# A change to a kernel

A Trainium2 kernel in raw Bass for eight cores. Each change is traced through the code before it is run; then its result is given, and at the end why.

## The inputs

From the reference program:

~~~python
kernel_name = 'mk_adj_resnorm_d2_adj_256_c4acf1'
~~~

The reference program's inputs, by name, type and shape, before any split over the cores:

~~~text
x: float32 [128, 128, 256]
adj: float32 [128, 128, 128]
L0_gnn_w_se: float32 [3, 256]
L0_gnn_b_se: float32 [3]
L0_gnn_conv1_w: float32 [256, 256, 1]
L0_gnn_bn1_g: float32 [256]
L0_gnn_bn1_b: float32 [256]
L0_gnn_bn1_m: float32 [256]
L0_gnn_bn1_v: float32 [256]
L0_gnn_conv2_w: float32 [256, 256, 17]
L0_gnn_bn2_g: float32 [256]
L0_gnn_bn2_b: float32 [256]
L0_gnn_bn2_m: float32 [256]
L0_gnn_bn2_v: float32 [256]
L0_gnn_w_msg: float32 [256, 256]
L0_gnn_b_msg: float32 [256]
L0_gnn_w_ih: float32 [768, 512]
L0_gnn_b_ih: float32 [768]
L0_gnn_w_hh: float32 [768, 256]
L0_gnn_b_hh: float32 [768]
L1_gnn_weight: float32 [256, 256]
L1_gnn_bias: float32 [256]
~~~

## The kernel

This version passes the check below. Parts that the changes do not touch are left out, as marked.

~~~python
from collections import namedtuple
from contextlib import ExitStack
import concourse.bass as bass
from concourse import mybir
F32 = mybir.dt.float32
F32R = mybir.dt.float32r
ALU = mybir.AluOpType
ACT = mybir.ActivationFunctionType
CORES = 8
BATCH = 128
P = 128
KT = 2
D = KT * P
GB = 4
# ... lines 15 to 22 left out
NODE_WINDOWS = P // OUTS
WINDOW = OUTS + TAPS - 1
FREQS = WINDOW // 2
FREQ_ROWS = 2 * FREQS
ROWS = P
WINDOWS = NODE_WINDOWS * FREQ_ROWS // ROWS
# ... lines 29 to 46 left out
def wait(engine, semaphore, count):
    if not isinstance(count, int) or count > 0:
        engine.wait_ge(semaphore, count)
def rounded_parts(engine, chain, high, low, value):
    sem, n = chain
    engine.tensor_copy(high, value).then_inc(sem, 1)
    engine.wait_ge(sem, n + 1)
    engine.tensor_tensor(low, value, high.bitcast(F32), ALU.subtract).then_inc(sem, 1)
# ... lines 55 to 78 left out
def layer_tensors(nc):
# ... lines 80 to 82 left out
    plans = (
# ... lines 84 to 90 left out
        {WEIGHTS_FREE: tuple((f"{name}_{part}", shape, F32R) for name, shape in
                             (("w_msg", [P, KT, D]), ("w_1", [P, KT, D]), ("inv", [ROWS, WINDOWS, P]))
                             for part in ("high", "low")),
# ... lines 94 to 109 left out
    for name, shape in (("w_msg_raw", [P, KT, D]), ("w_hh_raw", [P, KT, 3 * D]), ("w_ih_raw", [P, 2 * KT, 3 * D]),
                        ("inv_raw", [ROWS, WINDOWS, P]), ("mean_matrix", [P, P])):
# ... lines 112 to 116 left out
RowsStage = namedtuple("RowsStage", "sync gpsimd scalar vector tensor spectrum sums s_f s_s s_tm s_th s_tl")
def transform_rows_and_taps(nc, *tensors):
    FIRST_STAGE["tensors"] = tensors
def rows_and_taps(nc, ctx, banks, xT, conv1_wT, bn1, identity, row_dft, taps, tap_dft, weights, spectra, w_seT, se_bias, s_nodes):
# ... lines 121 to 124 left out
    def sem(name):
        return ctx.enter_context(nc.semaphore("tr_" + name))
    w_raw = sb("conv1_raw", [P, KT, W_OUT])
    w = [sb(f"conv1_{part}", [P, KT, W_OUT], F32R) for part in ("high", "low")]
    x = [sb(f"x_{i}", [P, KT, 2 * P]) for i in range(2)]
    xp = [[sb(f"x_{part}_{i}", [P, KT, 2 * P], F32R) for part in ("high", "low")] for i in range(2)]
# ... lines 131 to 138 left out
    hp = [[sb(f"h_{part}_{i}", [P, 2, D], F32R, lower) for part in ("high", "low")] for i in range(2)]
    dft_raw = sb("row_dft_raw", [P, COLS // 2], memory=lower)
    dft = [sb(f"row_dft_{part}", [P, COLS // 2], F32R, lower) for part in ("high", "low")]
# ... lines 142 to 172 left out
    def spectrum(act, q, k):
        act.wait_ge(s_f, KT * q + k + 1)
        act.activation(spectra[:, k, :, bass.ts(q, 2 * NODE_WINDOWS)].rearrange("p r (b w) -> p b r w", b=2),
                       sums(k), ACT.Copy).then_inc(s_s, 1)
# ... lines 177 to 180 left out
    def sync(sp):
        def load_x(q):
            if q >= 2:
                sp.wait_ge(s_xl, q - 1)
            cols = slice((q % 2) * 2 * P, (q % 2 + 1) * 2 * P)
            sp.dma_start(x[q % 2][:], xT[q // 2][:, :, cols].rearrange("k p c -> p k c")).then_inc(s_x[q % 2], 16)
        def load_taps(q, first=0):
            if q >= 2:
                sp.wait_ge(s_tm, groups(q - 2)[-1] + 1)
            sp.dma_start(taps_in[q % 2][:, first:len(groups(q))], taps[:, groups(q)[first]:groups(q)[-1] + 1]).then_inc(s_taps[q % 2], 16)
        sp.dma_start(tdft[:], tap_dft).then_inc(s_tdft, 16)
        sp.dma_start(taps_in[0][:, 0:OFIRST], taps[:, 0:OFIRST]).then_inc(s_taps_first, 16)
        sp.dma_start(bn[:, 0:4], bn1).then_inc(s_bn_in, 16)
        sp.dma_start(ident[:], identity).then_inc(s_ident, 16)
        sp.dma_start(w_raw[:, :, 0:D], conv1_wT).then_inc(s_w_in, 16)
        sp.wait_ge(s_pool, 5)
        sp.dma_start(w_raw[:, :, D:D + SE], w_seT.rearrange("(k p) m -> p k m", p=P)[:, :, 0:SE]).then_inc(s_w_in, 16)
        for row in (0, 32):
            sp.dma_start(se_raw[row:row + 1, 0:SE], se_bias[0:SE].rearrange("s o -> o s")).then_inc(s_se_in, 16)
        load_taps(0, OFIRST)
        load_x(0)
        sp.dma_start(dft_raw[:], row_dft).then_inc(s_dft, 16)
# ... lines 203 to 207 left out
    def gpsimd(pool):
# ... lines 209 to 215 left out
        for n, (to, of, other, op) in enumerate(((3, 3, 4, ALU.add), (3, 3, 5, ALU.pow), (0, 0, 3, ALU.mult),
                                                 (2, 2, 0, ALU.mult), (1, 1, 2, ALU.subtract))):
            pool.tensor_tensor(bn[:, to], bn[:, of], bn[:, other], op).then_inc(s_bn, 1)
            pool.wait_ge(s_bn, n + 1)
        for q in range(PAIRS):
            pool.wait_ge(s_xh, q + 1)
            pool.tensor_tensor(xp[q % 2][1][:], x[q % 2][:], xp[q % 2][0][:].bitcast(F32), ALU.subtract).then_inc(s_xl, 1)
    def scalar(act):
        def x_high(q):
# ... lines 225 to 227 left out
            act.activation(xp[q % 2][0][:], x[q % 2][:], ACT.Copy).then_inc(s_xh, 1)
        def taps_high(of):
            for g in of:
                act.wait_ge(s_tm, g + 1)
                act.activation(weights_of(0, g), transformed(g), ACT.Copy).then_inc(s_th, 1)
# ... lines 233 to 243 left out
        for q in range(PAIRS):
# ... lines 245 to 249 left out
            if q + 1 < PAIRS:
                for k in range(KT):
                    spectrum(act, q, k)
    def vector(dve):
        def taps_low(of):
            for g in of:
                dve.wait_ge(s_th, g + 1)
                dve.tensor_tensor(weights_of(1, g), transformed(g), weights_of(0, g).bitcast(F32), ALU.subtract).then_inc(s_tl, 1)
# ... lines 258 to 274 left out
        dve.tensor_tensor(bias[32:64, 0:D], b_bank[32:64, D:2 * D], bias[32:64, 0:D].bitcast(F32), ALU.subtract).then_inc(s_w, 1)
        dve.tensor_tensor(bias[32:64, D:W_OUT], se_raw[32:64, :], bias[32:64, D:W_OUT].bitcast(F32), ALU.subtract).then_inc(s_w, 1)
# ... lines 277 to 285 left out
        def h_low(q):
            for b in range(2 * q, 2 * q + 2):
                dve.wait_ge(s_hh, b + 1)
                dve.tensor_copy(s_nodes[:, b, :], c_banks[b % 3][:, D:W_OUT])
                dve.scalar_tensor_tensor(hp[q % 2][1][:, b % 2, :], c_banks[b % 3][:, 0:D], 0.0,
                                         hp[q % 2][0][:, b % 2, :].bitcast(F32), ALU.max, ALU.subtract).then_inc(s_hl, 1)
# ... lines 292 to 296 left out
    def tensor(pe):
        def conv1(q):
            i = q % 2
            pe.wait_ge(s_xl, q + 1)
            for b in range(2):
                wait(pe, s_hl, 2 * q + b - 2)
# ... lines 303 to 309 left out
        def taps_of(q, of):
            for g in of:
                wait(pe, s_tl, g - TAP_BANKS + 1)
                for k in range(KT):
                    rows = slice(k * FREQ_ROWS, (k + 1) * FREQ_ROWS)
                    mm = nc.tensor.matmul(transformed(g)[:, rows], taps_in[q % 2][:, g - groups(q)[0], k * P:(k + 1) * P],
                                          tdft[:], start=True, stop=True)
                mm.then_inc(s_tm, 1)
        def dft_of(q):
# ... lines 319 to 322 left out
            for k in range(KT):
                if q >= 1:
                    pe.wait_ge(s_s, KT * (q - 1) + k + 1)
                for b in range(2):
                    for n, (l, r) in enumerate(((0, 0), (0, 1), (1, 0))):
                        mm = nc.tensor.matmul(f_banks[k][:, b * D:(b + 1) * D],
                                              hp[i][l][:, b, k * P:(k + 1) * P], dft[r][:], start=n == 0, stop=n == 2)
                mm.then_inc(s_f, 1)
        pe.wait_ge(s_pool, 3)
        for _ in range(WARM_UP):
# ... lines 333 to 337 left out
        for n in range(2 * KT):
            mm = nc.tensor.matmul(b_bank[:, n * P:(n + 1) * P], all_ones[:], diag[:, n * P:(n + 1) * P], start=True, stop=True)
        mm.then_inc(s_bc, 1)
# ... lines 341 to 350 left out
    return RowsStage(sync, gpsimd, scalar, vector, tensor, spectrum, sums, s_f, s_s, s_tm, s_th, s_tl)
def products_and_layers(nc, weights, spectra, ready, work_space, free, xT, adjT, sources, products_f, out):
    with ExitStack() as ctx:
# ... lines 354 to 356 left out
        def sem(name):
            return ctx.enter_context(nc.semaphore("gl_" + name))
        def bank(name):
            return ctx.enter_context(nc.psum_tensor("gl_" + name, [P, COLS], F32))
        def pair(name, shape):
            return [sb(f"{name}_{part}", shape, F32R) for part in ("high", "low")]
        hf_both = [work_space(f"hf_{part}", [P, KT, 4, P], F32R) for part in ("high", "low")]
# ... lines 364 to 367 left out
        s_high, s_low, s_square = (work_space(f"s_{name}", [P, BATCHES, SE]) for name in ("high", "low", "square"))
        norm, norm_high, norm_low = (work_space(f"s_norm{part}", [P, BATCHES]) for part in ("", "_high", "_low"))
        w_msg, w_ih, w_hh, w_1, inv, msgp = ([ready[f"{name}_{part}"] for part in ("high", "low")]
                                             for name in ("w_msg", "w_ih", "w_hh", "w_1", "inv", "msg"))
# ... lines 372 to 374 left out
        xp = [[ready[f"x{i}_{part}"] for part in ("high", "low")] for i in range(2)]
# ... lines 376 to 380 left out
        yf = [sb(f"spectra_in_{j}", [ROWS, 2 * WINDOWS, D]) for j in range(2)]
        yfp = pair("yf", [ROWS, 2 * WINDOWS, D])
# ... lines 383 to 396 left out
        x2 = sb("x2", [P, GB, D])
# ... lines 398 to 411 left out
        msg_sum = [e, a]
        def msg_banks(m):
            return (gate_banks[0], gate_banks[2]) if m == 1 else (work[0], work[1])
        def conv_banks(m):
            return (work[0], work[1]) if m else (work[3], work[4])
# ... lines 417 to 420 left out
        def z_parts(g, k):
# ... lines 422 to 424 left out
            return [(slice(h * half, (h + 1) * half), bank_[:, 0:half]) for h, bank_ in enumerate((gate_banks[2], gate_banks[1]))]
# ... lines 426 to 443 left out
        def yf_parts(m, j):
            place = yfp if j == 0 else nmpp[m % 2 if m else 1]
            return [t[:] if j == 0 else t[:].rearrange("p k (b d) -> p (k b) d", d=D) for t in place]
# ... lines 447 to 459 left out
        s_vec = sem("vectors_loaded")
        s_mean_matrix = sem("mean_matrix_set")
        s_mean = sem("w_1_mean")
        s_centred = sem("w_1_centred")
        s_wh = sem("weights_high")
        s_wl = sem("weights_low")
        s_inv = sem("inverse_split")
        s_chain = sem("vector_chain")
        s_init = sem("constants_ready")
        s_lines = sem("se_lines")
        s_turned = sem("se_lines_turned")
# ... lines 471 to 476 stand in the diff
        for name in ("x_high", "x_low", "yf_high", "yf_low", "xc_sum", "xc", "xc_high", "xc_low", "spread", "e", "a",
                     "a_high", "a_low", "adj_high", "adj_low", "msg_sum", "msg_high", "msg_low", "nmp_part", "nmp_sum", "nmp_high",
                     "nmp_low", "r_tanh", "hn_half", "z_tanh", "rn", "n_in", "n_done", "diff", "zdiff", "nx",
                     "u_done", "stats", "moments", "var", "rstd", "x2", "x2b", "u_high", "u_low",
                     "sup_high", "sup_low", "shift", "yshift", "res_beside", "y", "ystats", "ymoments", "yvar", "yrstd", "res",
                     "pe_msg", "pe_dist", "pe_nmp", "pe_r", "pe_hn", "pe_in", "pe_z",
                     "pe_yf", "conv_nodes", "pe_convT", "pe_uT", "pe_sup", "pe_out"):
            S[name] = sem("q_" + name)
        s_out = sem("out_stored")
        block = ctx.enter_context(nc.Block())
        pieces = [("w_msg", slice(0, KT)), ("w_hh", slice(0, 1)), ("w_hh", slice(1, 2))]
# ... lines 488 to 498 left out
        def split(piece, which):
            name, part = pieces[piece]
            return ready[f"{name}_{which}"][:, part]
# ... lines 502 to 506 left out
        def low_rows(engine, f, done):
            engine.wait_ge(s_hh, f - 1)
            engine.tensor_tensor(hf[f % 2][1], spectra[:, :, 2 * f:2 * f + 2, :], hf[f % 2][0].bitcast(F32), ALU.subtract).then_inc(done, 1)
        def steps(step):
            for g in range(GROUPS + 2):
                step(g, g % 2, g < GROUPS, g + 1 < GROUPS, 0 <= g - 1 < GROUPS, 0 <= g - 2)
        @block.sync
        def _(sp):
            def load_x(m):
                wait(sp, S["u_done"], KT * (m - 1))
                sp.dma_start(x[m % 2][:], xT[m].rearrange("k p c -> p k c")).then_inc(s_x[m % 2], 16)
            def load_adj(m):
# ... lines 519 to 527 stand in the diff
            for name in small:
                sp.dma_start(ready[name][:], sources[name]).then_inc(s_vec, 16)
            sp.dma_start(ready["inv_raw"][:], sources["inverse"]).then_inc(s_inv_in, 16)
            to = products_f.rearrange("b w f r o -> (b w) f r o")
            for f in range(FREQS):
                if f == ROWS_FREE:
                    sp.wait_ge(s_mm, ROWS_FREE)
                    load_x(0)
                if f == FIRST_FREE:
                    sp.wait_ge(s_mm, FIRST_FREE)
                    load_adj(0)
                    load_x(1)
                sp.wait_ge(s_y, 2 * (f + 1))
                sp.dma_start(to[:, f], yf_out[f % Y_BUFFERS][:]).then_inc(stored[f % Y_BUFFERS], 16)
                if f < len(pieces):
                    name, part = pieces[f]
                    src = sources[name].rearrange("(k p) m -> p k m", p=P)[:, part]
                    if f == W_1:
                        sp.wait_ge(s_wl, split_after[W_MSG] + 1)
                    sp.dma_start(raw(f), src).then_inc(s_load[f], 16)
            for i in range(Y_BUFFERS):
                sp.wait_ge(stored[i], 16 * len(range(i, FREQS, Y_BUFFERS)))
# ... lines 550 to 552 left out
            def step(g, i, now, ahead, behind, last):
# ... lines 554 to 559 left out
                if behind:
                    wait(sp, S["adj_low"], g - 1)
                    sp.dma_start(adj_o[:], adjT[g - 1]).then_inc(s_adjo, 16)
                if last:
                    for batches in result_parts(g - 2):
                        cut = slice(batches.start, batches.stop)
                        if g - 2 == GROUPS - 2:
                            sp.wait_ge(S["res_beside"], GB)
                        else:
                            sp.wait_ge(S["res"], GB * min(g - 2, GROUPS - 2) + batches.stop)
                        sp.dma_start(out[bass.ts(g - 2, GB)][cut].rearrange("b n d -> n b d"), res_of(g - 2)[:, cut]).then_inc(s_out, 16)
            steps(step)
            sp.wait_ge(s_out, 16 * (GROUPS + 1))
        @block.gpsimd
        def _(pool):
            def spread_lines(m):
                half, cut = (m * GB) // SE_HALF, slice((m * GB) % SE_HALF, (m * GB) % SE_HALF + GB)
                pool.wait_ge(s_turned_in, 1)
                wait(pool, S["pe_dist"], m)
# ... lines 579 to 582 left out
            for f in range(2, FREQS):
# ... lines 584 to 598 left out
                if f == 7:
                    pool.wait_ge(s_chain, 5)
                    pool.tensor_tensor(bn_raw[:, 1], bn_raw[:, 1], bn_raw[:, 2], ALU.subtract).then_inc(s_chain, 1)
                if f == 8:
                    pool.tensor_tensor(bg[:, 0:2, :], bg_raw[:, 0:2, :], bg_raw[:, 3:5, :], ALU.add).then_inc(s_chain, 1)
                    pool.tensor_scalar(bg[:, 2, :], bg_raw[:, 2, :], 1.0, None, ALU.mult).then_inc(s_chain, 1)
                if f == 9:
                    pool.tensor_scalar(bg[:, 3, :], bg_raw[:, 5, :], 1.0, None, ALU.mult).then_inc(s_chain, 1)
                    pool.wait_ge(s_chain, 9)
                    pool.tensor_scalar(bg[:, 0:2, :], bg[:, 0:2, :], 0.5, None, ALU.mult).then_inc(s_chain, 1)
                    pool.tensor_scalar(bg[:, 3, :], bg[:, 3, :], 0.5, None, ALU.mult).then_inc(s_chain, 1)
                    pool.wait_ge(s_chain, 11)
                if f == FIRST_FREE:
                    spread_lines(0)
            pool.wait_ge(s_mm, FREQS)
# ... lines 614 to 619 stand in the diff
                    pool.wait_ge(S["adj_high"], g)
                    high, low = adj_parts(g - 1)
                    pool.tensor_tensor(low, adj_o[:], high.bitcast(F32), ALU.subtract).then_inc(S["adj_low"], 1)
                def biased_rows():
                    if now:
                        wait(pool, S["y"], 2 * (g - 1))
                    for b in range(GB):
                        pool.wait_ge(S["x2"], GB * (g - 1) + b + 1)
                        pool.tensor_tensor(biased(g - 1)[:, b, :], x2[:, b, :], bl1[:], ALU.add).then_inc(S["x2b"], 1)
                def graph_deviations():
                    norm = graph_norm(g - 2)
                    for part, batches in enumerate(result_parts(g - 2)):
# ... lines 632 to 645 left out
                if last and now:
# ... lines 647 to 649 left out
                if last and not now:
# ... lines 651 to 657 left out
        def _(act):
            def high_rows(f):
                act.wait_ge(s_mm, f - 1)
                act.activation(hf[f % 2][0], spectra[:, :, 2 * f:2 * f + 2, :], ACT.Copy).then_inc(s_hh, 1)
            def x_high(m):
                act.wait_ge(s_x[m % 2], 16 * (m // 2 + 1))
                wait(act, S["pe_z"], KT * (m - 1))
                act.activation(xp[m % 2][0][:], x[m % 2][:], ACT.Copy).then_inc(S["x_high"], 1)
            def messages_high(m):
                for h in range(2):
                    act.wait_ge(S["msg_sum"], KT * m + h + 1)
                    wait(act, S["pe_nmp"], KT * m)
                    act.activation(msgp[0][:, h, :], msg_sum[h][:], ACT.Relu).then_inc(S["msg_high"], 1)
            def exponentials(m):
                act.wait_ge(S["pe_dist"], m + 1)
                act.wait_ge(S["msg_low"], KT * (m + 1))
                act.activation(e[:], work[2][:], ACT.Exp).then_inc(S["e"], 1)
            def neighbours_high(m):
                for k in range(KT):
                    act.wait_ge(S["pe_nmp"], KT * m + k + 1)
                    for h in range(2):
                        act.activation(nmp_of(k, h), nmp_sums(k, h)[:, 1], ACT.Copy).then_inc(S["nmp_part"], 1)
                for k in range(KT):
# ... lines 681 to 693 stand in the diff
            def conv_high(m):
                for k in range(KT):
                    act.wait_ge(S["xc_sum"], KT * m + k + 1)
                    act.activation(xc[:, k, :], xc[:, k, :], ACT.Relu, bias=bn_raw[:, 1, k:k + 1]).then_inc(S["xc"], 1)
                act.wait_ge(S["xc"], KT * (m + 1))
                wait(act, S["pe_z"], KT * (m - 1))
                act.activation(xcp[m % 2][0][:], xc[:], ACT.Copy).then_inc(S["xc_high"], 1)
            rows.scalar(act)
            act.wait_ge(rows.s_s, KT * (PAIRS - 1))
            for f in range(2):
                to, of = first_rows(0, f)
                act.activation(to, of, ACT.Copy).then_inc(s_hh_first, 1)
            for k in range(KT):
                act.wait_ge(rows.s_f, KT * (PAIRS - 1) + k + 1)
                for b in range(2):
                    to, of = last_pair(0, k)
                    act.activation(to[:, b], of[:, b], ACT.Copy).then_inc(s_hh_first, 1)
            for k in range(KT):
                act.wait_ge(s_hl_first, 2 + 2 * (k + 1))
                rows.spectrum(act, PAIRS - 1, k)
            act.wait_ge(rows.s_s, KT * PAIRS)
            for f in range(FREQS):
# ... lines 716 to 718 left out
                wait(act, s_y, 2 * (f - 1))
                parts = slice(1, 2) if f == 0 else slice(0, 2)
                act.activation(b_copy[f % 2][:, parts], b_banks[f % 2][:, parts], ACT.Copy).then_inc(s_b, 1)
                for piece in turns.get(f, ()):
                    if piece == W_1:
                        act.wait_ge(s_centred, KT)
                    else:
                        act.wait_ge(s_load[piece], 16)
                    act.activation(split(piece, "high"), raw(piece), ACT.Copy).then_inc(s_wh, 1)
                if f == FIRST_FREE - 3:
                    x_high(0)
                if f == FIRST_FREE - 1:
                    act.wait_ge(s_turned, 1)
                    act.activation(turned[:].rearrange("p h n -> p (h n)"), work[2][:], ACT.Copy).then_inc(s_turned_in, 1)
                if f == FIRST_FREE + 1:
                    messages_high(0)
                if f == FIRST_FREE + 2:
# ... lines 736 to 743 stand in the diff
            conv_high(0)
            messages_high(1)
            spectra_high(1, 1)
            exponentials(1)
            def step(g, i, now, ahead, behind, last):
                def gate_tanh(k):
                    act.wait_ge(S["pe_r"], KT * g + k + 1)
                    if k == 0:
                        wait(act, S["n_done"], KT * g)
                    act.activation(r[:, k, :], bank_r(g, k)[:], ACT.Tanh, bias=bg[:, 0, k:k + 1], scale=0.5).then_inc(S["r_tanh"], 1)
                def hidden_half(k):
                    act.wait_ge(S["pe_hn"], KT * g + k + 1)
                    wait(act, S["rn"], KT * g + k)
                    act.activation(hn[:], gate_banks[1 + k][:], ACT.Identity, bias=bg[:, 3, k:k + 1], scale=0.5).then_inc(S["hn_half"], 1)
                def candidate(k):
                    act.wait_ge(S["n_in"], KT * g + k + 1)
                    if k == 0:
                        wait(act, S["nx"], KT * g)
                    act.activation(n[:, k, :], r[:, k, :], ACT.Tanh, bias=bg[:, 2, k:k + 1]).then_inc(S["n_done"], 1)
                def u_high(m, k):
                    for part, (cut, _) in enumerate(z_parts(m, k)):
                        act.wait_ge(S["u_done"], KT * m + k + 1 + part)
                        wait(act, S["pe_sup"], m)
                        act.activation(up[0][:, k, cut], u[:, k, cut], ACT.Copy).then_inc(S["u_high"], 1)
                def adj_high():
                    act.wait_ge(s_adjo, 16 * g)
                    wait(act, S["pe_out"], 2 * (g - 1))
                    act.activation(adj_parts(g - 1)[0], adj_o[:], ACT.Copy).then_inc(S["adj_high"], 1)
                def last_adj_high():
                    act.wait_ge(s_adjo, 16 * (g + 1))
                    act.wait_ge(S["pe_z"], KT * g)
                    act.activation(adj_parts(g)[0], adj_o[:], ACT.Copy).then_inc(S["adj_high"], 1)
                def z_tanh(k):
                    if k == 0:
                        wait(act, S["zdiff"], KT * g)
# ... lines 779 to 796 left out
                if ahead and g >= 1:
                    spectra_high(g + 1, 0)
# ... lines 799 to 801 left out
                if ahead:
                    wait(act, S["xc_low"], g + 1)
                    conv_nodes(g + 1, 0)
                    if g >= 1:
                        spectra_high(g + 1, 1)
# ... lines 807 to 819 left out
                if behind and not now:
                    for b in range(GB):
                        if b % 2 == 0:
                            act.wait_ge(S["shift"], b // 2 + 1)
                        act.activation(x2[:, b, :], row_banks(now)[b // 2][:, (b % 2) * D:(b % 2 + 1) * D], ACT.Identity,
                                       bias=shift[:, 0, b:b + 1], scale=rstd[:, 0, b:b + 1]).then_inc(S["x2"], 1)
# ... lines 826 to 843 left out
        def _(dve):
            def se_lines(turn):
# ... lines 846 to 853 left out
                if turn == 1:
# ... lines 855 to 857 left out
                    dve.tensor_tensor(s_low[:], s_, s_high[:], ALU.subtract).then_inc(s_lines, 1)
# ... lines 859 to 866 left out
                if turn == 3:
# ... lines 868 to 870 left out
                    dve.tensor_tensor(norm_low[:], norm[:], norm_high[:], ALU.subtract).then_inc(s_lines, 1)
# ... lines 872 to 880 left out
            def message_sums(m):
                dve.wait_ge(S["pe_msg"], m + 1)
                wait(dve, S["nmp_low"], KT * m)
                for h in range(2):
                    dve.tensor_tensor(msg_sum[h][:].rearrange("p (b d) -> p b d", b=2), msg_banks(m)[h][:].rearrange("p (b d) -> p b d", b=2),
                                      bmsg[:].unsqueeze(1).broadcast_to([P, 2, D]), ALU.add).then_inc(S["msg_sum"], 1)
            def messages_low(m):
                for h in range(2):
                    dve.wait_ge(S["msg_high"], KT * m + h + 1)
                    dve.scalar_tensor_tensor(msgp[1][:, h, :], msg_sum[h][:], 0.0, msgp[0][:, h, :].bitcast(F32), ALU.max, ALU.subtract).then_inc(S["msg_low"], 1)
            def adjacency(m):
# ... lines 892 to 898 left out
                dve.tensor_tensor(ap[1], a[:], ap[0].bitcast(F32), ALU.subtract).then_inc(S["a_low"], 1)
            def neighbours_low(m):
                for k in range(KT):
                    for h in range(2):
                        dve.wait_ge(S["nmp_part"], GB * m + 2 * k + h + 1)
                        dve.tensor_tensor(nmp_of(k, h), nmp_sums(k, h)[:, 0], nmp_of(k, h), ALU.add).then_inc(S["nmp_sum"], 1)
                for k in range(KT):
                    dve.wait_ge(S["nmp_high"], KT * m + k + 1)
                    dve.tensor_tensor(nmpp[m % 2][1][:, k, :], nmp[k][:], nmpp[m % 2][0][:, k, :].bitcast(F32), ALU.subtract).then_inc(S["nmp_low"], 1)
            def x_low(m):
                dve.wait_ge(S["x_high"], m + 1)
                dve.tensor_tensor(xp[m % 2][1][:], x[m % 2][:], xp[m % 2][0][:].bitcast(F32), ALU.subtract).then_inc(S["x_low"], 1)
            def conv_low(m):
# ... lines 912 to 920 stand in the diff
                for k in range(KT):
                    dve.scalar_tensor_tensor(xc[:, k, :], conv_banks(m)[k][:], bn_raw[:, 0, k:k + 1], x[m % 2][:, k, :], ALU.mult, ALU.add).then_inc(S["xc_sum"], 1)
            rows.vector(dve)
            for f in range(2):
                dve.wait_ge(s_hh_first, f + 1)
                (to, of), (high, _) = first_rows(1, f), first_rows(0, f)
                dve.tensor_tensor(to, of, high.bitcast(F32), ALU.subtract).then_inc(s_hl_first, 1)
            for k in range(KT):
                dve.wait_ge(s_hh_first, 2 + 2 * (k + 1))
                (to, of), (high, _) = last_pair(1, k), last_pair(0, k)
                for b in range(2):
                    dve.tensor_tensor(to[:, b], of[:, b], high[:, b].bitcast(F32), ALU.subtract).then_inc(s_hl_first, 1)
            for f in range(FREQS):
# ... lines 934 to 941 left out
                else:
                    dve.tensor_tensor(to[:, 0, :], a_sum[:, 0, :], b_sum[:, 1, :], ALU.subtract).then_inc(s_y, 1)
                    dve.tensor_tensor(to[:, 1, :], a_sum[:, 1, :], b_sum[:, 0, :], ALU.add).then_inc(s_y, 1)
                se_lines(f - 1)
                if f == WEIGHTS_FREE:
                    dve.wait_ge(s_inv_in, 16)
                    rounded_parts(dve, (s_inv, 0), inv[0][:], inv[1][:], ready["inv_raw"][:])
                if f == CENTRE_TURN:
                    dve.wait_ge(s_mean, 1)
                    for k in range(KT):
                        dve.tensor_tensor(raw(W_1)[:, k], raw(W_1)[:, k], mean_bank[:, 0:D], ALU.subtract).then_inc(s_centred, 1)
                    dve.wait_ge(s_centred, KT)
                for piece in turns.get(f, ()):
                    dve.wait_ge(s_wh, split_after[piece] + 1)
                    dve.tensor_tensor(split(piece, "low"), raw(piece), split(piece, "high").bitcast(F32), ALU.subtract).then_inc(s_wl, 1)
                if f == FIRST_FREE - 3:
                    x_low(0)
                if f == FIRST_FREE + 1:
                    message_sums(0)
                    messages_low(0)
                if f == FIRST_FREE + 2:
                    adjacency(0)
# ... lines 964 to 971 stand in the diff
            messages_low(1)
            spectra_low(1, 1)
            adjacency(1)
            def step(g, i, now, ahead, behind, last):
                gate_in = (2, 0)
                def reset_and_sum(k):
                    dve.wait_ge(S["r_tanh"], KT * g + k + 1)
                    dve.wait_ge(S["hn_half"], KT * g + k + 1)
                    dve.scalar_tensor_tensor(r[:, k, :], r[:, k, :], 1.0, hn[:], ALU.add, ALU.mult).then_inc(S["rn"], 1)
                    dve.wait_ge(S["rn"], KT * g + k + 1)
                    dve.wait_ge(S["pe_in"], KT * g + k + 1)
                    dve.tensor_tensor(r[:, k, :], gate_banks[gate_in[k]][:], r[:, k, :], ALU.add).then_inc(S["n_in"], 1)
                def u_low(m, k):
                    for part, (cut, _) in enumerate(z_parts(m, k)):
                        dve.wait_ge(S["u_high"], KT * m + k + 1 + part)
                        dve.tensor_tensor(up[1][:, k, cut], u[:, k, cut], up[0][:, k, cut].bitcast(F32), ALU.subtract).then_inc(S["u_low"], 1)
                def blend(k):
                    dve.wait_ge(S["n_done"], KT * g + k + 1)
                    if k == 0:
                        wait(dve, S["pe_uT"], g)
                        wait(dve, S["u_low"], KT * g)
                    dve.tensor_tensor(u[:, k, :], x[i][:, k, :], n[:, k, :], ALU.subtract).then_inc(S["diff"], 1)
                    dve.tensor_tensor(n[:, k, :], x[i][:, k, :], n[:, k, :], ALU.add).then_inc(S["nx"], 1)
                    for part, (cut, _) in enumerate(z_parts(g, k)):
# ... lines 996 to 1011 left out
                def graph_rows(h):
                    if g - 2 < GROUPS - 1:
                        wait(dve, S["res"], GB * (g - 2))
# ... lines 1015 to 1021 left out
                def results(m):
                    norm = graph_norm(m)
                    if m < GROUPS - 1:
                        wait(dve, s_out, 16 * m)
                    for part, batches in enumerate(result_parts(m)):
                        dve.wait_ge(S["yrstd"], m + 1 + part)
                        for b in batches:
                            dve.tensor_scalar(res_of(m)[:, b, :], y_of(m)[:, b, :], moments[:, norm, b, 0:1], rstd[:, norm, b:b + 1],
                                              ALU.subtract, ALU.mult).then_inc(S["res"], 1)
                def support_low(batches=range(GB)):
                    for b in batches:
                        if b % 2 == 0:
                            dve.wait_ge(S["sup_high"], GB * (g - 1) + b + 2)
                        dve.scalar_tensor_tensor(supp[1][:, b, :], support_of(g - 1, b),
                                                 rstd[:, 0, b:b + 1], supp[0][:, b, :].bitcast(F32),
                                                 ALU.mult, ALU.subtract).then_inc(S["sup_low"], 1)
                if last and now:
# ... lines 1039 to 1041 left out
                if last and not behind:
# ... lines 1043 to 1057 left out
                if behind:
                    if now:
                        u_low(g - 1, 1)
                        dve.wait_ge(S["rstd"], g)
                        wait(dve, S["x2b"], GB * (g - 1))
                        for b in range(GB):
                            dve.tensor_scalar(x2[:, b, :], row_banks(now)[b // 2][:, (b % 2) * D:(b % 2 + 1) * D],
                                              moments[:, 0, b, 0:1], rstd[:, 0, b:b + 1], ALU.subtract, ALU.mult).then_inc(S["x2"], 1)
# ... lines 1066 to 1077 left out
                if ahead and g >= 1:
                    spectra_low(g + 1, 0)
                    message_sums(g + 1)
                    messages_low(g + 1)
                if last and now:
                    results(g - 2)
                if ahead and g >= 1:
                    spectra_low(g + 1, 1)
# ... lines 1086 to 1101 left out
        def _(pe):
            def products(out_, pairs, first=True, last=True):
                calls = [c for l, r_ in pairs for c in ((l[0], r_[0]), (l[0], r_[1]), (l[1], r_[0]))]
                for j, (l, r_) in enumerate(calls):
                    mm = nc.tensor.matmul(out_, l, r_, start=first and j == 0, stop=last and j == len(calls) - 1)
                return mm
# ... lines 1108 to 1111 left out
            def conv_terms(i, m):
                return [(weight(w_ih, k, m), row_parts(xcp[i], k)) for k in range(KT)]
            def neighbour_terms(i, m):
                return [(weight(w_ih, KT + k, m), row_parts(nmpp[i], k)) for k in range(KT)]
            def row_parts(pair_, k):
                return [p[:, k, :] for p in pair_]
            def multiply(f):
# ... lines 1119 to 1121 left out
                wait(pe, s_hh, f - 1)
                wait(pe, s_y, 2 * (f - 1))
                for r_, bank_ in ((0, a_banks[f % 2]), (1, b_banks[f % 2])):
                    parts = slice(r_, r_ + 1) if f == 0 else slice(0, 2)
                    j = 0
                    for l, m in ((0, 0), (0, 1), (1, 0)):
                        if (f, r_, m) == (0, 0, 1):
                            pe.wait_ge(rows.s_tl, OGROUPS)
                        if (r_, l) == (0, 1):
                            if f == 0:
                                pe.wait_ge(s_hl_first, 6)
                            wait(pe, s_hl, f - 1)
                        for k in range(KT):
                            cut = slice(k * FREQ_ROWS + 2 * f + parts.start, k * FREQ_ROWS + 2 * f + parts.stop)
                            mm = nc.tensor.matmul(bank_[:, parts], hf[f % 2][l][:, k, r_, :], weights[m][:, cut, 0:D], start=j == 0, stop=j == 5)
                            j += 1
                mm.then_inc(s_mm, 1)
            def turn_lines():
                pe.wait_ge(s_lines, 20)
                for part, lines in enumerate((left, right)):
                    for half in range(2):
                        mm = nc.tensor.transpose(work[2][:, bass.ts(2 * part + half, P)],
                                                 lines[:, bass.ts(half, SE_HALF), :].rearrange("p b r -> p (b r)"), ident[:])
                mm.then_inc(s_turned, 1)
# ... lines 1146 to 1151 stand in the diff
            def distances(m):
                pe.wait_ge(S["spread"], m + 1)
# ... lines 1154 to 1163 stand in the diff
                    for b in range(GB):
                        at = (b % 2) * D + k * P
                        mm = nc.tensor.transpose(conv_banks(m)[k][:, b * P:(b + 1) * P], xc[:, b // 2, at:at + P], ident[:])
                mm.then_inc(S["pe_convT"], 1)
            def neighbour_sums(m):
                pe.wait_ge(S["a_low"], m + 1)
                pe.wait_ge(S["msg_low"], KT * (m + 1))
                for k in range(KT):
                    for b in range(GB):
                        cols = slice(b * P, (b + 1) * P)
                        d0 = (b % 2) * D + k * P
                        to = nmp_banks[k][b // 2][:, (b % 2) * D:(b % 2 + 1) * D]
                        high, low = [p[:, b // 2, d0:d0 + P] for p in msgp]
                        nc.tensor.matmul(to.rearrange("p (s n) -> p s n", s=2), high, a_parts[:, :, cols], start=True, stop=False)
                        mm = nc.tensor.matmul(to[:, 0:P], low, ap[0][:, cols], start=False, stop=True)
                    mm.then_inc(S["pe_nmp"], 1)
            rows.tensor(pe)
            for f in range(FREQS):
                multiply(f)
                if f == MEAN_TURN:
                    pe.wait_ge(s_load[W_1], 16)
                    pe.wait_ge(s_mean_matrix, 1)
                    for k in range(KT):
                        mm = nc.tensor.matmul(mean_bank[:, 0:D], ready["mean_matrix"][:], raw(W_1)[:, k], start=k == 0, stop=k == KT - 1)
                    mm.then_inc(s_mean, 1)
# ... lines 1189 to 1195 left out
            pe.wait_ge(S["msg_sum"], KT)
            pe.wait_ge(s_wl, split_after[W_HH] + 1)
            products(bank_z(0, 0)[:], x_terms(0, KT), last=False)
# ... lines 1199 to 1204 left out
            products(bank_r(0, 1)[:], x_terms(0, 1), last=False)
            pe.wait_ge(S["msg_sum"], 2 * KT)
            pe.wait_ge(S["nmp_low"], KT)
            pe.wait_ge(s_wl, len(pieces))
            products(bank_r(0, 0)[:], x_terms(0, 0) + neighbour_terms(0, 0), last=False)
# ... lines 1210 to 1212 left out
            products(bank_z(0, 0)[:], neighbour_terms(0, KT)[:1], first=False, last=False)
            turn_conv(0)
            products(bank_z(0, 0)[:], neighbour_terms(0, KT)[1:], first=False, last=False)
            products(gate_banks[1][:], x_terms(0, 2 * KT)).then_inc(S["pe_hn"], 1)
            distances(1)
            products(gate_banks[2][:], neighbour_terms(0, 2 * KT), last=False)
            products(bank_r(0, 1)[:], neighbour_terms(0, 1), first=False, last=False)
            def step(g, i, now, ahead, behind, last):
                def gate_r(k):
                    if k == 0:
                        wait(pe, S["n_in"], KT * g)
                    elif g > 0:
                        pe.wait_ge(S["hn_half"], KT * g + 1)
                    bank_ = bank_r(g, k)[:]
# ... lines 1227 to 1239 stand in the diff
                    else:
                        wait(pe, S["r_tanh"], KT * g)
                    products(gate_banks[1 + k][:], x_terms(i, 2 * KT + k)).then_inc(S["pe_hn"], 1)
                def gate_in(k):
                    if k == 1:
                        pe.wait_ge(S["z_tanh"], KT * g + 1)
                    else:
                        wait(pe, S["z_tanh"], KT * g)
                    begun = (g, k) == (0, 0)
                    terms = [] if begun else neighbour_terms(i, 2 * KT + k)
                    products(gate_banks[2 * (1 - k)][:], terms + conv_terms(i, 2 * KT + k), first=not begun).then_inc(S["pe_in"], 1)
                def gate_z(k):
# ... lines 1252 to 1256 left out
                    terms = [] if begun else x_terms(i, KT + k) + neighbour_terms(i, KT + k)
                    for cut, sums in z_parts(g, k):
                        cut_terms = [(w, [p[:, cut] for p in r_]) for w, r_ in terms + conv_terms(i, KT + k)]
                        products(sums, cut_terms, first=not begun).then_inc(S["pe_z"], 1)
# ... lines 1261 to 1263 left out
                def graph_sums():
# ... lines 1265 to 1267 left out
                    for b in range(GB):
# ... lines 1269 to 1273 left out
                        mm = products(out_banks[b // 2][:, (b % 2) * D:(b % 2 + 1) * D],
                                      [([p[:, cols] for p in adj_parts(g - 2)], [p[:, b, :] for p in supp])])
                        if b % 2:
                            mm.then_inc(S["pe_out"], 1)
                def last_rows():
                    halves = result_parts(g - 1)
                    def turn(part):
                        for k in range(KT):
                            pe.wait_ge(S["u_done"], KT * (g - 1) + k + 1 + k * part)
                            for b in halves[part]:
                                mm = turn_rows(k, b)
                        mm.then_inc(S["pe_uT"], 1)
                    def support(b, k, parts):
                        for l, w in parts:
                            mm = nc.tensor.matmul(support_of(g - 1, b), up[l][:, k, b * P:(b + 1) * P], w_1[w][:, k, :],
                                                  start=(l, w, k) == (0, 0, 0), stop=(l, k) == (1, KT - 1))
                        return mm
# ... lines 1291 to 1303 left out
                        pe.wait_ge(S["u_high"], KT * g + part)
                        for b in batches:
                            support(b, KT - 1, ((0, 0), (0, 1)))
                    graph_sums()
                    for part, batches in enumerate(halves):
                        pe.wait_ge(S["u_low"], KT * g + part)
                        for b in batches:
                            mm = support(b, KT - 1, ((1, 0),))
                        mm.then_inc(S["pe_sup"], 1)
                if behind and not now:
                    last_rows()
                elif last:
                    graph_sums()
                if now:
                    gate_r(0)
                    if g >= 1:
                        gate_hn(0)
                if behind and now:
                    pe.wait_ge(S["u_done"], KT * g)
                    if last:
                        pe.wait_ge(S["y"], 2 * (g - 1))
                    else:
                        pe.wait_ge(S["xc_sum"], KT * (g + 1))
                    for b in range(GB):
                        for k in range(KT):
                            mm = turn_rows(k, b)
                    mm.then_inc(S["pe_uT"], 1)
                if now:
# ... lines 1332 to 1338 stand in the diff
                if ahead:
                    if g >= 1:
                        pe.wait_ge(S["msg_sum"], KT * (g + 2))
                    else:
                        pe.wait_ge(S["z_tanh"], 1)
                    transform_back(g + 1, 0)
                if ahead and g >= 1:
                    distances(g + 1)
                if behind and now:
                    pe.wait_ge(S["u_low"], KT * g)
                    for b in range(GB):
                        mm = products(support_of(g - 1, b),
                                      [([p[:, k, b * P:(b + 1) * P] for p in up], [p[:, k, :] for p in w_1]) for k in range(KT)])
                    mm.then_inc(S["pe_sup"], 1)
# ... lines 1353 to 1356 left out
                if now:
                    gate_hn(1)
# ... lines 1359 to 1367 left out
def _fourier_constants():
# ... lines 1369 to 1371 left out
        both = np.stack([np.cos(angle), sign * np.sin(angle)], axis=2)
# ... lines 1373 to 1384 left out
    inverse = np.zeros((WINDOWS, NODE_WINDOWS // WINDOWS, FREQ_ROWS, P))
    for w in range(NODE_WINDOWS):
        v, part = divmod(w, NODE_WINDOWS // WINDOWS)
        inverse[v, part, :, w * OUTS:(w + 1) * OUTS] = waves(np.arange(OUTS), -1).T * weight[:, None] / WINDOW
    return {"tap_dft": tap_dft.reshape(P, -1).astype(np.float32),
            "row_dft": row_dft.reshape(P, -1).astype(np.float32),
            "inverse_dft": inverse.reshape(WINDOWS, ROWS, P).transpose(1, 0, 2).astype(np.float32)}
# ... lines 1392 to 1433 left out
def kernel(**inputs):
# ... lines 1435 to 1446 left out
    weights = [blocks(f"taps_spectrum_{part}", [P, KT * FREQ_ROWS, OPAD], F32R) for part in ("high", "low")]
# ... lines 1448 to 1457 left out
~~~

## The check

Each version is built for the chip and then run in the instruction-level simulator with its race detector on. The run must end, and the outputs must be finite and agree with the reference within bounds. A version can fail by a data race, a semaphore race, a deadlock, NaN or inf, wrong values, a read of memory that it has not written, or a refusal by the build. The simulator fills memory that was never written with NaN and refuses most reads of bytes that still belong to an earlier tile. The race detector takes semaphore waits and drains, with what follows from them, as order. Queue order serves between TensorE's matmuls and transposes, except in the row-tile case below; on another engine it does not order a compute instruction's write after an earlier compute instruction's read, whatever the distance. It also counts as data races, when nothing orders them, two engines on one PSUM bank and 32-partition quadrant, reads included; two matmuls from different row tiles of one tiling mode into one bank and quadrant; and two Pool instructions in which different Q7 cores both read or both write the same 16 partitions, the cores being counted from each operand's start partition. A wait on an engine's compute instruction covers its earlier compute instructions. Most reads of SBUF or PSUM bytes last written under another tensor's name are refused, padding included.

## Change 1, to the kernel above

~~~diff
--- before.py
+++ after.py
@@ -471,6 +471,8 @@
         s_turned_in = sem("se_lines_copied")
         s_x = [sem(f"x_loaded_{i}") for i in range(2)]
         s_yf = [sem(f"spectra_loaded_{j}") for j in range(2)]
+        s_yf_first = [[sem(f"first_spectra_loaded_{j}_{v}") for v in range(WINDOWS)] for j in range(2)]
+        s_yfh_first, s_yfl_first = sem("first_spectra_high"), sem("first_spectra_low")
         s_adj = sem("adj_loaded")
         s_adjo = sem("adj_o_loaded")
         S = {}
@@ -519,9 +521,16 @@
                 wait(sp, S["a"], m)
                 sp.dma_start(adj[:], adjT[m]).then_inc(s_adj, 16)
             def load_spectra(m, j):
-                wait(sp, S["yf_low"], 2 * (m - 1) + j + 1)
+                if m == 1:
+                    sp.wait_ge(s_yfl_first, WINDOWS * (j + 1))
+                elif m > 1:
+                    sp.wait_ge(S["yf_low"], 2 * (m - 2) + j + 1)
                 spectrum = products_f[bass.ts(2 * m + j, 2)].rearrange("b (v w) f r o -> (w f r) (b v) o", v=WINDOWS)
-                sp.dma_start(yf[j][:], spectrum).then_inc(s_yf[j], 16)
+                if m == 0:
+                    for v in range(WINDOWS):
+                        sp.dma_start(yf[j][:, v::WINDOWS, :], spectrum[:, v::WINDOWS, :]).then_inc(s_yf_first[j][v], 16)
+                else:
+                    sp.dma_start(yf[j][:], spectrum).then_inc(s_yf[j], 16)
             rows.sync(sp)
             sp.wait_ge(rows.s_f, KT * PAIRS)
             sp.wait_ge(rows.s_tl, OGROUPS)
@@ -614,6 +623,7 @@
             pool.memset(minus_half[:], -0.5).then_inc(s_init, 1)
             pool.memset(eps[:], EPS).then_inc(s_init, 1)
             pool.wait_ge(s_init, 2)
+            pool.wait_ge(S["msg_sum"], 2 * KT)
             spread_lines(1)
             def step(g, i, now, ahead, behind, last):
                 def adj_low():
@@ -681,13 +691,17 @@
                     act.wait_ge(S["nmp_sum"], GB * m + 2 * (k + 1))
                     act.activation(nmpp[m % 2][0][:, k, :], nmp[k][:], ACT.Copy).then_inc(S["nmp_high"], 1)
             def spectra_high(m, j):
-                act.wait_ge(s_yf[j], 16 * (m + 1))
+                act.wait_ge(s_yf[j], 16 * m)
                 if j == 0:
                     wait(act, S["pe_yf"], 2 * m - 1)
                 else:
                     wait(act, S["pe_yf"], 2 * m)
                     wait(act, S["pe_z"], KT * (m - 1))
                 act.activation(yf_parts(m, j)[0], yf[j][:], ACT.Copy).then_inc(S["yf_high"], 1)
+            def first_spectra_high(j):
+                for v in range(WINDOWS):
+                    act.wait_ge(s_yf_first[j][v], 16)
+                    act.activation(yf_parts(0, j)[0][:, v::WINDOWS, :], yf[j][:, v::WINDOWS, :], ACT.Copy).then_inc(s_yfh_first, 1)
             def conv_nodes(m, j):
                 act.wait_ge(S["pe_yf"], 2 * m + j + 1)
                 act.activation(xc[:, j, :], conv_banks(m)[j][:], ACT.Copy).then_inc(S["conv_nodes"], 1)
@@ -736,8 +750,8 @@
                     exponentials(0)
                     x_high(1)
             neighbours_high(0)
-            spectra_high(0, 0)
-            spectra_high(0, 1)
+            first_spectra_high(0)
+            first_spectra_high(1)
             conv_nodes(0, 0)
             conv_nodes(0, 1)
             spectra_high(1, 0)
@@ -912,9 +926,15 @@
                 dve.wait_ge(S["xc_high"], m + 1)
                 dve.tensor_tensor(xcp[m % 2][1][:], xc[:], xcp[m % 2][0][:].bitcast(F32), ALU.subtract).then_inc(S["xc_low"], 1)
             def spectra_low(m, j):
-                dve.wait_ge(S["yf_high"], 2 * m + j + 1)
+                dve.wait_ge(S["yf_high"], 2 * (m - 1) + j + 1)
                 high, low = yf_parts(m, j)
                 dve.tensor_tensor(low, yf[j][:], high.bitcast(F32), ALU.subtract).then_inc(S["yf_low"], 1)
+            def first_spectra_low(j):
+                high, low = yf_parts(0, j)
+                for v in range(WINDOWS):
+                    dve.wait_ge(s_yfh_first, WINDOWS * j + v + 1)
+                    dve.tensor_tensor(low[:, v::WINDOWS, :], yf[j][:, v::WINDOWS, :], high[:, v::WINDOWS, :].bitcast(F32),
+                                      ALU.subtract).then_inc(s_yfl_first, 1)
             def conv_sums(m):
                 dve.wait_ge(S["pe_convT"], m + 1)
                 dve.wait_ge(S["x_high"], m + 1)
@@ -964,8 +984,8 @@
             x_low(1)
             neighbours_low(0)
             message_sums(1)
-            spectra_low(0, 0)
-            spectra_low(0, 1)
+            first_spectra_low(0)
+            first_spectra_low(1)
             conv_sums(0)
             spectra_low(1, 0)
             conv_low(0)
@@ -1146,6 +1166,8 @@
             def message(m):
                 pe.wait_ge(S["x_low"], m + 1)
                 for b in range(GB):
+                    if m >= 2 and b % 2 == 0:
+                        pe.wait_ge(S["x2"], GB * (m - 2) + b + 2)
                     to = msg_banks(m)[b // 2][:, (b % 2) * D:(b % 2 + 1) * D]
                     mm = products(to, [([p[:, k, b * P:(b + 1) * P] for p in xp[m % 2]], [p[:, k, :] for p in w_msg]) for k in range(KT)])
                 mm.then_inc(S["pe_msg"], 1)
@@ -1154,10 +1176,15 @@
                 wait(pe, S["e"], m)
                 nc.tensor.matmul(work[2][:], turned[:, (m * GB) // SE_HALF, :], spread[:], start=True, stop=True).then_inc(S["pe_dist"], 1)
             def transform_back(m, j):
-                pe.wait_ge(S["yf_low"], 2 * m + j + 1)
                 parts = [p.rearrange("r (b w) o -> r w b o", w=WINDOWS) for p in yf_parts(m, j)]
-                products(conv_banks(m)[j][:].rearrange("p (b o) -> p b o", b=2),
-                         [([p[:, v, :] for p in inv], [p[:, v] for p in parts]) for v in range(WINDOWS)]).then_inc(S["pe_yf"], 1)
+                if m > 0:
+                    pe.wait_ge(S["yf_low"], 2 * (m - 1) + j + 1)
+                for v in range(WINDOWS):
+                    if m == 0:
+                        pe.wait_ge(s_yfl_first, WINDOWS * j + v + 1)
+                    mm = products(conv_banks(m)[j][:].rearrange("p (b o) -> p b o", b=2), [([p[:, v, :] for p in inv], [p[:, v] for p in parts])],
+                                  first=v == 0, last=v == WINDOWS - 1)
+                mm.then_inc(S["pe_yf"], 1)
             def turn_conv(m):
                 pe.wait_ge(S["conv_nodes"], 2 * (m + 1))
                 for k in range(KT):
@@ -1227,13 +1254,12 @@
                     if g > 0:
                         products(bank_, x_terms(i, k), last=False)
                     if k == 0:
-                        pe.wait_ge(S["xc_low"], g + 1)
-                    mm = products(bank_, conv_terms(i, k), first=False, last=g == 0)
-                    if k == 0:
                         pe.wait_ge(S["nmp_low"], KT * (g + 1))
                     if g > 0:
-                        mm = products(bank_, neighbour_terms(i, k), first=False)
-                    mm.then_inc(S["pe_r"], 1)
+                        products(bank_, neighbour_terms(i, k), first=False, last=False)
+                    if k == 0:
+                        pe.wait_ge(S["xc_low"], g + 1)
+                    products(bank_, conv_terms(i, k), first=False).then_inc(S["pe_r"], 1)
                 def gate_hn(k):
                     if k == 1:
                         pe.wait_ge(S["n_in"], KT * g + 1)
@@ -1332,7 +1358,6 @@
                     gate_in(0)
                     gate_z(0)
                 if ahead and g >= 1:
-                    pe.wait_ge(S["x2"], GB * g)
                     message(g + 1)
                 if now:
                     gate_r(1)
~~~

### Trace

1. The hunks in order.
 - Semaphores: `s_yf_first[j][v]` (one per j and window part), `s_yfh_first` and `s_yfl_first` are added.
 - Sync `load_spectra`: the m=0 load is cut into WINDOWS DMAs per j. The waits for m=1 and m>1 change. Touches `yf[j]`, `s_yf`.
 - Pool: a wait on `S["msg_sum"]` at 2*KT before `spread_lines(1)`.
 - ACT `spectra_high`: `s_yf` count becomes 16*m. `first_spectra_high(j)` is added and replaces both m=0 calls.
 - DVE `spectra_low`: `yf_high` count is shifted by 2. `first_spectra_low(j)` is added and replaces both m=0 calls.
 - PE `message`: per-half waits on `x2` for m >= 2. The one wait before `message(g + 1)` goes.
 - PE `transform_back`: split over v, new wait counts.
 - PE `gate_r`: neighbour terms now come before conv terms.

2. Shapes. `yf[j]` is [ROWS, 2*WINDOWS, D]. `yf_parts` with j=1 views nmpp as `"p k (b d) -> p (k b) d"`. With KT=2 and a row of GB*P = 512 against D=256 that gives 4 blocks, so 2*WINDOWS = 4 and WINDOWS = 2. The slice `v::WINDOWS` names blocks {0, 2} for v=0 and {1, 3} for v=1. In the source `"(b v)"` the index is 2b+v, so these are both batches of part v. The two slices cover all four blocks. In nmpp, k steps 512 and b steps 256, so the merged dimension steps 256 and a stepped slice is regular. Every operand is [128, 2, 256] with partitions on dim 0. Partition use is unchanged.

3. The m=0 loads. Could two DMAs share a semaphore and meet a wait early? Each (j, v) has its own, and ACT waits for 16 on it, the full count the Trainium skill's DMA page demands. For m=0 the old wait had count 2*(−1)+j+1 <= 0, which is none, so nothing is lost there.

4. ACT then DVE at m=0. ACT writes high part (j, v) and increments `s_yfh_first` to 2j+v+1: 1, 2, 3, 4. DVE waits `WINDOWS * j + v + 1`: 1, 2, 3, 4. DVE's read of `yf[j]` follows the DMA through ACT's wait. The old m=0 waits on `pe_yf` and `pe_z` had counts −1, 0 and −2, so the new function drops none that acted. Its two calls come after `neighbours_high(0)`, as before, and `neighbours_high(0)` writes nmpp[0] while `yf_parts(0, 1)` is nmpp[1].

5. Reloads of `yf[j]`. At m=1, j=0 sync waits `s_yfl_first` >= 2, meaning both low pieces of j=0; j=1 waits for 4. Each low piece follows its high piece and its DMA, so the old readers and writers are all closed. At m=2 the count is `2 * (m - 2) + j + 1`, 1 and 2; `yf_low` now counts (1,0) as 1 and (1,1) as 2, agreeing. At m=3 it is 3 and 4, also agreeing.

6. `s_yf[j]`: now first incremented at m=1, reaching 16, and ACT waits 16*1. At m=2 it waits 32. The m=2 DMA is issued after `yf_low` of m=1, which follows ACT's wait for 16, so no two loads on one semaphore are in flight together. DVE's `2 * (m - 1) + j + 1` gives 1, 2 at m=1 and 3, 4 at m=2; ACT's `yf_high` has the same numbering.

7. Overwrite of the split parts. `spectra_high(1, 0)` waits `pe_yf` >= 1 and writes yfp; `spectra_high(1, 1)` waits for 2 and writes nmpp[1], which `transform_back(0, 1)` read. Does `pe_yf` still rise once per call? `mm.then_inc(S["pe_yf"], 1)` stands after the v loop, on the last matmul, so yes. The low parts are closed by DVE's wait on ACT's high write.

8. `transform_back(0, j)`. PE waits 2j+1 before v=0 and 2j+2 before v=1, the values of step 4. Flags: start only for v=0, first call; stop only for v=1, last call. The six matmuls are the old six in the old order, and only a wait falls between them. Starting earlier on work[3] or work[4]: could an older reader remain? The first low piece comes in DVE order after `neighbours_low(0)` and `message_sums(1)`, and ACT's first high piece after `neighbours_high(0)`. A wait on a compute instruction covers that engine's earlier compute instructions, so the former order holds. While v=0 of j=0 runs, DVE and ACT work in SBUF on the v=1 pieces and later ones. `inv` was split on DVE at f == WEIGHTS_FREE, before all of this.
 For m>0 the wait is `2 * (m - 1) + j + 1`, as `yf_low` counts.

9. Pool wait. `msg_sum` reaches 4 after `message_sums(1)`. Does that need `spread_lines(1)`? DVE needs `pe_msg` >= 2 and `nmp_low` >= 2. PE's own `pe.wait_ge(S["msg_sum"], 2 * KT)` stands before `distances(1)`, the reader of the second spread, so 4 must come without that spread. The first chain uses `spread_lines(0)`, issued in the f loop. The memsets `minus_half` and `eps` precede the new wait. No cycle.

10. `message` with m = g+1 at g=1: before b=0 the wait is `GB * 0 + 2` = 2, before b=2 it is 4. At g=2 they are 6 and 8. The removed wait was GB*g = 4 and 8, so the final count is the same. The first half writes `msg_banks(2)[0]` = work[0]. DVE's x2 reads `row_banks(now)[b // 2]`, batches 0 and 1 from bank index 0. If `row_banks(True)` is work[0], work[1] in that order, the first two x2 close bank 0, and DVE's remaining reads are in the other bank, so no bank conflict. The definition of `row_banks` is left out; an order swap is not shown. The statistics reads come before x2, since x2 uses `moments` and follows `rstd`. m=0 and m=1 wait for nothing new, and m=1 writes gate banks.
 Later PE work after `message` has the full x2 count of 4g before it, as earlier.

11. `gate_r`. For g=0, k=0: the bank was begun with x and neighbour terms and `last=False`; PE waits `nmp_low` >= 2 and `xc_low` >= 1, then conv terms close it. k=1 likewise was begun with both. For g>0: x terms start, neighbour terms go in with `first=False, last=False`, conv terms stop and increment `pe_r`. Each term occurs once. Can swapping the waits deadlock? Between them PE now runs only matmuls without an increment; for g>0 both waits had to pass before `pe_r` earlier as well, and at g=0 PE has already waited for `nmp_low` >= 2 ahead of `gate_r`. Only rounding order changes.

12. Names and counts: `mm` is set on every v trip. Semaphores grow by 2*2+2 = 6; the total cannot be formed from the printed lines. No memory grows.

13. Weighing. No count disagrees and no producer is missing. The riskiest new access is PE's write of work[0] after only half of x2, closed by `pe.wait_ge(S["x2"], GB * (m - 2) + b + 2)` provided the row banks pair by index. Next is the stepped slicing, regular by step 2. The forecast is a pass.

Verdict before the run: it passes the check (chance of passing: 85 in 100).

### Result

The version passed the check. It also gave the right result on a Trainium2 chip.

## Why change 1 passed

A near version failed with a data race:

~~~text
PsumBankConflict: PSUM bank conflict (core 0): PE WRITE(gl_gate_1) and the earlier Activation READ(gl_gate_1) both use PSUM bank 1, partitions 0-31, and nothing orders them: the earlier instruction is Activation instruction #163 and engine PE is only synchronized with Activation instructions through #155.
Prior Instruction I-851 : ACT Activation out=[dt.float32@a_64_set+256:[[512, 128], [1, 256]]] in=[dt.float32@gl_gate_1_set+128:[[512, 128], [256, 2], [1, 128]], 0, 1, 0] func=ActivationFunctionType.Copy  update:S[gl_q_nmp_part]++1
[cut]
~~~

From that version to this one:

~~~diff
--- before.py
+++ after.py
@@ -1255,13 +1255,10 @@
                         products(bank_, x_terms(i, k), last=False)
                     if k == 0:
-                        if g > 0:
-                            gate_hn(0)
-                        pe.wait_ge(S["xc_low"], g + 1)
-                    mm = products(bank_, conv_terms(i, k), first=False, last=g == 0)
-                    if k == 0:
                         pe.wait_ge(S["nmp_low"], KT * (g + 1))
                     if g > 0:
-                        mm = products(bank_, neighbour_terms(i, k), first=False)
-                    mm.then_inc(S["pe_r"], 1)
+                        products(bank_, neighbour_terms(i, k), first=False, last=False)
+                    if k == 0:
+                        pe.wait_ge(S["xc_low"], g + 1)
+                    products(bank_, conv_terms(i, k), first=False).then_inc(S["pe_r"], 1)
                 def gate_hn(k):
                     if k == 1:
@@ -1346,4 +1343,6 @@
                 if now:
                     gate_r(0)
+                    if g >= 1:
+                        gate_hn(0)
                 if behind and now:
                     pe.wait_ge(S["u_done"], KT * g)
~~~

The easiest place to break is the reordered `gate_r`, because of what runs after it. `gate_hn(0)` writes `gate_banks[1]`, and `neighbours_high` reads neighbour sums from that bank. What protects it is `pe.wait_ge(S["nmp_low"], KT * (g + 1))` inside `gate_r(0)`, followed later by `gate_hn(0)`. `nmp_low` waits for `nmp_high`, that for `nmp_sum`, and that for `nmp_part`. So the ACT and DVE reads of the sums are finished before PE overwrites the bank.

The near version called `gate_hn(0)` inside `gate_r(0)`, ahead of both the `xc_low` and the `nmp_low` waits. Its own `wait(pe, S["r_tanh"], KT * g)` concerns the previous group's gates. The message names the ACT copy I-851, which reads `gl_gate_1` and increments `gl_q_nmp_part`, as Activation #163, with PE ordered only through #155. The PE writer's line is not shown, but the code leaves `gate_hn(0)`: it writes `gate_banks[1]`, and its place is all that sets the near version's printed `gate_r` apart from that of the kernel before the change, which passed with its conv terms ahead of the `nmp_low` wait too.

The deciding rule is in the message and the PSUM page: two engines may not touch one bank and quadrant unordered. The unchanged kernel already kept `gate_hn(0)` after the `nmp_low` wait. The edit moves that wait ahead of the conv terms as well as the neighbour terms, and it still precedes `gate_hn(0)`.

The trace in hindsight. The forecast was right. Steps 4 to 8 decided most of it: the counts 1 to 4 on the first pieces, and `yf_low` and `yf_high` numbered from m=1, recount correctly. Step 11 checked the terms, flags and deadlock in `gate_r`, but did not ask which bank the following `gate_hn(0)` overwrites; that is the risk the near version met. Step 10 rested on the left-out `row_banks`. The result settles that doubt for the simulator's race detector: the waits at 2 and 4, then 6 and 8, are enough. Step 12's semaphore total could not be formed; the build accepted it.

To carry over. When waits or matmul groups are reordered on TensorE, list every later write to a PSUM bank that another engine still reads, and check that the wait ending the reader's chain still comes before that write.
